# A change to a kernel

A Trainium2 kernel in Tile for eight cores. Each change is traced through the code before it is run; then its result is given, and at the end why.

## The inputs

From the reference program:

~~~python
kernel_name = 'mk_cond_resid_d2_seqx_r4_f5b6bb'
~~~

The reference program's inputs, by name, type and shape, before any split over the cores:

~~~text
x: bfloat16 [16, 256, 256]
cond_1024: bfloat16 [16, 256]
L0_cond_Wx: bfloat16 [256, 1024]
L0_cond_Wh: bfloat16 [256, 1024]
L0_cond_b: bfloat16 [1024]
L1_cond_base_up: bfloat16 [256, 256]
L1_cond_base_down: bfloat16 [256, 256]
L1_cond_ln_gamma: bfloat16 [256]
L1_cond_ln_beta: bfloat16 [256]
L1_cond_W1: bfloat16 [256, 256]
L1_cond_bias1: bfloat16 [256]
L1_cond_W2: bfloat16 [256, 8192]
L1_cond_bias2: bfloat16 [8192]
~~~

## The kernel

This version passes the check below.

~~~python
from concourse import mybir
import concourse.bass as bass
from concourse.masks import make_identity
F = mybir.dt.float32
BF = mybir.dt.bfloat16
AF = mybir.ActivationFunctionType
ALU = mybir.AluOpType
ET = mybir.EngineType
T = 256
RING = 160
CH = 32
L1_CHUNKS = [(0, 128), (128, 64), (192, 32), (224, 16), (240, 16)]
SEND = {"PE": 31, "ACT": 26, "DVE": 28, "POOL": 27}
RECV = {"PE": 29, "ACT": 8, "DVE": 7, "POOL": 35}
INF = 1 << 60
def input_shard_spec():
    m = ("core_a", "core_b", "hbm")
    return {"x": (m, None, None), "cond_1024": (m, None)}
class Op:
    def __init__(self, eng, hold, lat, deps, emit, prio=(0, 0), fill=False, t0=0, opens=None, closes=None, bank=None, window=None, after=()):
        self.eng, self.hold, self.lat = eng, hold, lat
        self.deps = [d for d in deps if d is not None]
        self.after = [d for d in after if d is not None]
        self.emit, self.prio, self.fill = emit, prio, fill
        self.opens, self.closes, self.bank, self.window = opens, closes, bank, window
        self.ready = t0
        self.users = []
        self.start = None
def schedule(ops):
    for n, o in enumerate(ops):
        o.seq, o.ndep = n, len(o.deps) + len(o.after)
        for d in o.deps:
            d.users.append((o, True))
        for d in o.after:
            d.users.append((o, False))
    queue = {e: [] for e in ("PE", "ACT", "DVE", "POOL")}
    free = {e: 0 for e in queue}
    bank_free = {}
    for o in ops:
        if o.ndep == 0:
            queue[o.eng].append(o)
    order, now, left = [], 0, len(ops)
    def bank_ok(o):
        if o.bank is None:
            return True
        b = bank_free.get(o.bank, 0)
        return b <= now and (o.window is None or b == 0 or now <= b + o.window)
    while left:
        progressed = False
        for e, q in queue.items():
            if free[e] > now or not q:
                continue
            best, nxt = None, INF
            for o in q:
                if not o.fill:
                    if o.ready <= now:
                        if best is None or (o.prio, o.seq) < (best.prio, best.seq):
                            best = o
                    else:
                        nxt = min(nxt, o.ready)
            if best is None:
                for o in q:
                    if o.fill and o.ready <= now and now + o.hold <= nxt + 5 and bank_ok(o):
                        if best is None or (o.prio, o.seq) < (best.prio, best.seq):
                            best = o
            if best is None:
                continue
            o = best
            q.remove(o)
            o.start = now
            free[e] = now + o.hold
            order.append(o)
            left -= 1
            progressed = True
            if o.opens is not None:
                bank_free[o.opens] = INF
            if o.closes is not None:
                bank_free[o.closes] = now + o.lat + 60
            for u, data in o.users:
                u.ndep -= 1
                r = now + o.hold if not data or u.eng == e == "PE" else now + o.lat + SEND[e] + RECV[u.eng]
                u.ready = max(u.ready, r)
                if u.ndep == 0:
                    queue[u.eng].append(u)
        if progressed:
            continue
        c = []
        for e, q in queue.items():
            if q and free[e] > now:
                c.append(free[e])
            for o in q:
                if o.ready > now:
                    c.append(o.ready)
        for b in bank_free.values():
            if now < b < INF:
                c.append(b)
        if not c:
            assert any(o.window for q in queue.values() for o in q), "schedule is stuck"
            for q in queue.values():
                for o in q:
                    o.window = None
            continue
        now = min(c)
    return order
def kernel(tc, ins, outs):
    nc = tc.nc
    out = outs[0]
    x, cond = ins["x"], ins["cond_1024"]
    from contextlib import ExitStack
    with ExitStack() as stack:
        sb = stack.enter_context(tc.tile_pool(name="sb", bufs=1))
        ps = stack.enter_context(tc.tile_pool(name="ps", bufs=1, space=bass.MemoryType.PSUM))
        def st(shape, dt, name):
            return sb.tile(shape, dt, name=name)
        xF = st([64, 256], BF, "xF")
        xn = [st([128, 2, 256], BF, f"xn{b}") for b in range(2)]
        wx = st([128, 2, 1024], BF, "wx")
        wh = st([128, 2, 1024], BF, "wh")
        biasm = st([128, 1024], BF, "biasm")
        condn = st([2, 256], BF, "condn")
        gam = st([2, 256], BF, "gam")
        bet = st([2, 256], BF, "bet")
        bd = st([128, 2, 256], BF, "bd")
        bu = st([128, 2, 256], BF, "bu")
        w1 = st([128, 2, 256], BF, "w1")
        b1t = st([128, 2], BF, "b1t")
        w2 = st([128, 2, 8192], BF, "w2")
        b2t = st([128, 4, 2, 8], BF, "b2t")
        ident = st([128, 128], BF, "ident")
        identh = st([128, 128], BF, "identh")
        nc.scalar.preload_act_table_set("sigmoid_and_others")
        xr = x.rearrange("s t d -> t s d")
        nc.sync.dma_start(out=xF[:], in_=x[:, 0:CH, :])
        wxr = ins["L0_cond_Wx"].rearrange("(k p) n -> p k n", p=128)
        whr = ins["L0_cond_Wh"].rearrange("(k p) n -> p k n", p=128)
        nc.scalar.dma_start(out=wx[:, :, 0:512], in_=wxr[:, :, 0:512])
        nc.sync.dma_start(out=wx[:, :, 768:1024], in_=wxr[:, :, 768:1024])
        nc.scalar.dma_start(out=wh[:, :, 0:512], in_=whr[:, :, 0:512])
        nc.sync.dma_start(out=wh[:, :, 768:1024], in_=whr[:, :, 768:1024])
        nc.scalar.dma_start(out=wx[:, :, 512:768], in_=wxr[:, :, 512:768])
        nc.sync.dma_start(out=wh[:, :, 512:768], in_=whr[:, :, 512:768])
        nc.vector.memset(biasm[:].bitcast(F), 0.0)
        nc.gpsimd.dma_start(out=condn[:], in_=cond[:, :])
        make_identity(nc, ident[:])
        nc.gpsimd.dma_start(out=biasm[0:1, :], in_=ins["L0_cond_b"][:].unsqueeze(0))
        for b in range(2):
            nc.sync.dma_start(out=xn[b][:], in_=xr[b * 128:(b + 1) * 128])
        nc.gpsimd.dma_start(out=gam[:], in_=ins["L1_cond_ln_gamma"][:].unsqueeze(0).to_broadcast([2, 256]))
        nc.gpsimd.dma_start(out=bet[:], in_=ins["L1_cond_ln_beta"][:].unsqueeze(0).to_broadcast([2, 256]))
        nc.sync.dma_start(out=w1[:], in_=ins["L1_cond_W1"].rearrange("(k p) n -> p k n", p=128))
        nc.gpsimd.dma_start(out=b1t[:], in_=ins["L1_cond_bias1"].rearrange("(h p) -> p h", p=128))
        nc.sync.dma_start(out=bd[:], in_=ins["L1_cond_base_down"].rearrange("(k p) n -> p k n", p=128))
        nc.sync.dma_start(out=bu[:], in_=ins["L1_cond_base_up"].rearrange("(k p) n -> p k n", p=128))
        w2r = ins["L1_cond_W2"].rearrange("(k p) n -> p k n", p=128)
        for q in range(4):
            nc.sync.dma_start(out=w2[:, :, q * 2048:(q + 1) * 2048], in_=w2r[:, :, q * 2048:(q + 1) * 2048])
        nc.sync.dma_start(out=b2t[:], in_=ins["L1_cond_bias2"].rearrange("(w h p r) -> p w h r", w=4, h=2, p=128))
        mov2 = st([128, CH], BF, "mov2")
        mov4 = st([128, CH], BF, "mov4")
        nc.vector.memset(mov2[:], 2.0)
        nc.vector.memset(mov4[:], 4.0)
        xF2 = st([128, 2, 2 * CH], BF, "xF2")
        xF4 = st([128, 2, 2 * CH], BF, "xF4")
        xT2 = [[st([128, T], BF, f"xT2{s}{k}") for k in range(2)] for s in range(2)]
        xT4 = [[st([128, T], BF, f"xT4{s}{k}") for k in range(2)] for s in range(2)]
        h0g = st([128, 2, 2], BF, "h0g")
        hT = [[st([128, T + 1], BF, f"hT{s}{k}") for k in range(2)] for s in range(2)]
        whg = st([128, 2, 256], BF, "whg")
        GT = [[[st([128, 6], F, f"g{s}{k}{p}") for p in range(2)] for k in range(2)] for s in range(2)]
        TO = [st([128, 2], F, f"to{s}") for s in range(2)]
        JK = [[st([128, 4], F, f"jk{s}{k}") for k in range(2)] for s in range(2)]
        z = [[ps.tile([128, 512], F, name=f"z{s}{k}") for k in range(2)] for s in range(2)]
        zo = ps.tile([128, 512], F, name="zo")
        pL = ps.tile([128, 512], F, name="pL")
        pM, pP = pL[:, 0:256], pL[:, 256:512]
        pT = [ps.tile([128, 512], F, name=f"pT{k}") for k in range(2)]
        yT = [[st([128, T], BF, f"yT{s}{k}") for k in range(2)] for s in range(2)]
        gl = [[st([128, T], BF, f"gl{s}{k}") for k in range(2)] for s in range(2)]
        m1 = [[st([128, 256], BF, f"m1{s}{k}") for k in range(2)] for s in range(2)]
        m2 = [[st([128, 256], BF, f"m2{s}{k}") for k in range(2)] for s in range(2)]
        mine = [st([128, 2, 256], BF, f"mine{c}") for c in range(len(L1_CHUNKS))]
        every = [st([128, 8, 2, 256], BF, f"every{c}") for c in range(len(L1_CHUNKS))]
        for s in range(2):
            for k in range(2):
                for p in range(2):
                    nc.vector.memset(GT[s][k][p][:, 3:5], 1.0)
                nc.vector.memset(GT[s][k][0][:, 5:6], 0.0)
        ops = []
        def add(*a, **k):
            op = Op(*a, **k)
            ops.append(op)
            return op
        def pe(n, deps, emit, **k):
            h = max(27, n / 1.2)
            return add("PE", h, h + 133, deps, emit, **k)
        def act(n, deps, emit, psum=True, **k):
            h = (51 if psum else 93) + n * 0.833
            return add("ACT", h, h + (119 if psum else 109), deps, emit, **k)
        def dve(n, deps, emit, **k):
            h = 66 + n * 1.04
            return add("DVE", h, h + 93, deps, emit, **k)
        started = set()
        def mm(bank, o, lhsT, rhs, start=False):
            if bank is not None:
                start = bank not in started
                started.add(bank)
            nc.tensor.matmul(o, lhsT=lhsT, rhs=rhs, start=start, stop=True, skip_group_check=True)
        def wcol(g, hi):
            return {"i": 0, "f": 256, "o": 512, "g": 768}[g] + hi * 128
        xfirst = []
        for k in range(2):
            def e(k=k):
                nc.tensor.transpose(pT[k][:, 0:32].bitcast(BF), xF[:, k * 128:(k + 1) * 128], ident[0:64, 0:64])
            tr = pe(64, [], e, prio=(-9, 0), t0=2200)
            for dst, f in ((xF2, 2.0), (xF4, 4.0)):
                def e(k=k, dst=dst, f=f):
                    if k == 0:
                        nc.vector.tensor_scalar(dst[:, k, :], pT[k][:, 0:32].bitcast(BF), f, None, op0=ALU.mult)
                    else:
                        nc.scalar.mul(dst[:, k, :], pT[k][:, 0:32].bitcast(BF), f)
                xfirst.append((dve if k == 0 else act)(64, [tr], e, prio=(-9, 0)))
        xf = {(g, k): xfirst[2 * k + (1 if g == "g" else 0)] for g in "ifog" for k in range(2)}
        htr = []
        for k in range(2):
            def e(k=k):
                nc.tensor.transpose(pL[:, k:k + 1].bitcast(BF), condn[:, k * 128:(k + 1) * 128], ident[0:2, 0:2])
            htr.append(pe(2, [], e, prio=(-9, 1), t0=3400))
        h0 = {}
        for k in range(2):
            for s in range(2):
                def e(s=s, k=k):
                    nc.vector.tensor_scalar(hT[s][k][:, 0:1], pL[:, k:k + 1].bitcast(BF)[:, s:s + 1], 2.0, None, op0=ALU.mult)
                h0[(s, k)] = dve(1, htr, e, prio=(-7, s))
        def e():
            nc.vector.tensor_scalar(h0g[:].rearrange("p k s -> p (k s)"), pL[:, 0:2].bitcast(BF), 4.0, None, op0=ALU.mult)
        h0gop = dve(4, htr, e, prio=(-7, 0))
        def e():
            nc.vector.tensor_scalar(whg[:], wh[:, :, 768:1024], 2.0, None, op0=ALU.mult)
        wsc = dve(128, [], e, prio=(-5, 0), t0=4600)
        idh = dve(32, [], lambda: nc.vector.tensor_scalar(identh[:], ident[:], 0.5, None, op0=ALU.mult), prio=(-4, 0), t0=5000)
        xcopy = {}
        xlast = [h0gop] + list(h0.values())
        for b in range(2):
            for s in range(2):
                for k in range(2):
                    def e(b=b, s=s, k=k):
                        nc.tensor.transpose(pL[:, 0:64].bitcast(BF), xn[b][:, s, k * 128:(k + 1) * 128], ident[:])
                    tr = pe(128, xlast, e, prio=(-2, 0), fill=True, t0=9000)
                    def e1(b=b, s=s, k=k):
                        nc.vector.tensor_scalar(xT2[s][k][:, b * 128:(b + 1) * 128], pL[:, 0:64].bitcast(BF), 2.0, None, op0=ALU.mult)
                    xlast = [dve(128, [tr], e1, prio=(-2, 0), fill=True)]
                    for q in range(2):
                        def e2(b=b, s=s, k=k, q=q):
                            nc.scalar.mul(xT4[s][k][:, b * 128 + q * 64:b * 128 + (q + 1) * 64], pL[:, q * 32:(q + 1) * 32].bitcast(BF), 4.0)
                        xlast.append(act(64, [tr], e2, prio=(-2, 0), fill=True))
                    xcopy[(b, s, k)] = xlast
        gate_op = {}
        mul_op = {}
        step_mm = {}
        pre_ops = {}
        opend = [[], []]
        o_op = {}
        def ocols(t, n, s):
            a = (t % 128) * 4
            return zo[:, a:a + 4 * n].rearrange("p (t s m) -> p t s m", s=2, m=2)[:, :, s, :]
        def slot(t):
            return t % RING
        def prefill(c, s):
            t0 = c * CH
            blk = t0 // 128
            first = c == 0
            res = {}
            for bi in (0, 1, 2):
                bank = ("z", s, bi) if bi < 2 else "zo"
                deps0 = [] if first else xcopy[(blk, s, 0)] + xcopy[(blk, s, 1)]
                if bi < 2 and t0 >= RING:
                    def ez(s=s, bi=bi, t0=t0):
                        nc.vector.memset(z[s][bi][:, slot(t0) * 3:(slot(t0) + CH) * 3], 0.0)
                    zz = add("DVE", 7 + 3 * CH * 1.04, 90 + 3 * CH * 1.04, [gate_op[(s, bi, t0 - RING + CH - 1)]], ez, prio=(c, -1), fill=True, bank=bank, window=250)
                    deps0.append(zz)
                if bi == 2 and t0 >= 128:
                    def ez(s=s, t0=t0):
                        nc.vector.memset(ocols(t0, CH, s), 0.0)
                    deps0.append(add("DVE", 7 + 2 * CH * 1.04, 90 + 2 * CH * 1.04, [o_op[(s, t0 - 128 + CH - 1)]], ez, prio=(c, -1), fill=True, bank=bank, window=40))
                todo = [(g, bi) for g in "gif"] if bi < 2 else [("o", 0), ("o", 1)]
                lst = []
                for m, (g, hi) in enumerate(todo):
                    col = wcol(g, hi)
                    for j in range(3):
                        def e(s=s, bi=bi, m=m, g=g, col=col, j=j, t0=t0, bank=bank):
                            if bi < 2:
                                o = z[s][bi][:, slot(t0) * 3:(slot(t0) + CH) * 3].rearrange("p (t m) -> p t m", m=3)[:, :, m]
                            else:
                                o = ocols(t0, CH, s)[:, :, m]
                            if j == 0:
                                mm(bank, o, biasm[:, col:col + 128], (mov4 if g == "g" else mov2)[:])
                            else:
                                if first:
                                    xx = (xF4 if g == "g" else xF2)[:, j - 1, s * CH:(s + 1) * CH]
                                else:
                                    xx = (xT4 if g == "g" else xT2)[s][j - 1][:, t0:t0 + CH]
                                mm(bank, o, wx[:, j - 1, col:col + 128], xx)
                        if bi == 2 and not first:
                            opend[s].append((e, lst, deps0))
                            continue
                        if first:
                            lst.append(pe(CH, [] if j == 0 else [xf[(g, j - 1)]], e, prio=(-6, s), t0=3900 if j == 0 else {"g": 3500, "o": 5000}.get(g, 3100)))
                        else:
                            lst.append(pe(CH, deps0 if j == 0 else lst[-1:], e, prio=(c, 0), fill=True, bank=bank))
                res[bi] = lst
            pre_ops[(c, s)] = res
        hop = {(s, k): h0[(s, k)] for s in range(2) for k in range(2)}
        def step(t, s):
            c = t // CH
            newchunk = t % CH == 0
            grp = {0: [], 1: [], 2: []}
            for k in range(2):
                hd = [hop[(s, k)]]
                if t == 0:
                    hd.append(h0gop)
                    if s == 1:
                        hd.append(gate_op[(0, 1, 0)])
                elif t == 1:
                    hd.append(wsc)
                for hi in range(2):
                    for m, g in enumerate("gif"):
                        def e(k=k, hi=hi, m=m, g=g):
                            col = wcol(g, hi)
                            w, hh = wh[:, k, col:col + 128], hT[s][k][:, t:t + 1]
                            if g == "g":
                                if t == 0:
                                    hh = h0g[:, k, s:s + 1]
                                else:
                                    w = whg[:, k, hi * 128:(hi + 1) * 128]
                            mm(("z", s, hi), z[s][hi][:, slot(t) * 3 + m:slot(t) * 3 + m + 1], w, hh)
                        grp[hi].append(pe(1, hd + (pre_ops[(c, s)][hi] if newchunk else []), e, prio=(t, hi), opens=("z", s, hi), t0=4600 if g == "g" else 4300))
            if opend[s] and t % 2 == 0:
                e, lst, od = opend[s].pop(0)
                lst.append(pe(CH, grp[1][-1:] + lst[-1:] + od, e, prio=(t, 4)))
            for k in range(2):
                for hi in range(2):
                    def e(k=k, hi=hi):
                        col = wcol("o", hi)
                        mm("zo", ocols(t, 1, s)[:, 0, hi:hi + 1], wh[:, k, col:col + 128], hT[s][k][:, t:t + 1])
                    grp[2].append(pe(1, [hop[(s, k)], o_op.get((1 - s, t - 1 + s))] + (pre_ops[(c, s)][2] if newchunk else []), e, prio=(t, 5), opens="zo", t0=5400))
            def eo():
                nc.scalar.activation(TO[s][:], ocols(t, 1, s)[:, 0, :], AF.Tanh, scale=0.25)
            oo = o_op[(s, t)] = act(2, grp[2], eo, prio=(t, 2), closes="zo")
            p = t % 2
            for hi in range(2):
                G, GN = GT[s][hi][p], GT[s][hi][1 - p]
                def eg(hi=hi, G=G):
                    nc.scalar.activation(G[:, 0:3], z[s][hi][:, slot(t) * 3:slot(t) * 3 + 3], AF.Tanh, scale=0.25)
                g = act(3, grp[hi], eg, prio=(t, hi), closes=("z", s, hi))
                gate_op[(s, hi, t)] = g
                def et(hi=hi, G=G, GN=GN):
                    a = G[:]
                    in1 = bass.AP(a.tensor, a.offset, [list(a.ap[0]), [0, 2], [5, 2]])
                    nc.vector.tensor_tensor_reduce(
                        out=JK[s][hi][:].rearrange("p (a b) -> p a b", a=2),
                        in0=G[:, 1:5].rearrange("p (a b) -> p a b", a=2), in1=in1,
                        scale=0.5, scalar=0.0, op0=ALU.mult, op1=ALU.add, accum_out=GN[:, 5:6])
                tt = add("DVE", 81, 170, [g], et, prio=(t, hi))
                th = pT[hi][:, s:s + 1]
                def ec(hi=hi, GN=GN, th=th):
                    nc.scalar.activation(th, GN[:, 5:6], AF.Tanh)
                tcn = add("ACT", 94, 175, [tt, mul_op.get((1 - s, hi, t - 1 + s))], ec, prio=(t, -1))
                def em(hi=hi, th=th):
                    nc.vector.scalar_tensor_tensor(hT[s][hi][:, t + 1:t + 2], TO[s][:, hi:hi + 1], 1.0, th, op0=ALU.add, op1=ALU.mult)
                hop[(s, hi)] = mul_op[(s, hi, t)] = add("DVE", 72, 163, [tcn, oo], em, prio=(t, -1))
        wprio = (1, 0)
        def conditioning():
            f = dict(fill=True, prio=(1.5, 0))
            TB = 30000
            stats = st([2, 6], F, "stats")
            mv = st([2, 2], F, "mv")
            rstd = st([2, 1], F, "rstd")
            mhalf = st([2, 1], F, "mhalf")
            cnf = st([2, 256], F, "cnf")
            cnp = st([128, 256], BF, "cnp")
            cT = st([128, 2, 2], BF, "cT")
            b1f = st([128, 2], F, "b1f")
            u = st([128, 2, 2], F, "u")
            er = st([128, 2, 2], F, "er")
            hid = st([128, 2, 2], BF, "hid")
            AL = [st([128, 4, 32], BF, f"AL{h}") for h in range(2)]
            AR = [st([128, 4, 32], BF, f"AR{h}") for h in range(2)]
            LT = [st([128, 128], BF, f"LT{h}") for h in range(2)]
            RT = [st([128, 256], BF, f"RT{j}") for j in range(4)]
            nc.gpsimd.memset(mhalf[:], -0.5)
            nc.gpsimd.memset(cnp[:], 0.0)
            for h in range(2):
                nc.gpsimd.memset(AL[h][:], 0.0)
                nc.gpsimd.memset(AR[h][:], 0.0)
            for j in range(4):
                nc.gpsimd.memset(RT[j][:], 0.0)
            a = dve(256, [], lambda: nc.vector.bn_stats(out=stats[:], in_=condn[:]), t0=TB, **f)
            a = dve(6, [a], lambda: nc.vector.bn_aggr(out=mv[:], in_=stats[:]), **f)
            a = dve(1, [a], lambda: nc.vector.tensor_scalar(mv[:, 1:2], mv[:, 1:2], 1e-5, None, op0=ALU.add), **f)
            a = add("POOL", 600, 650, [a], lambda: nc.gpsimd.tensor_tensor(rstd[:], mv[:, 1:2], mhalf[:], ALU.pow))
            a = dve(256, [a], lambda: nc.vector.tensor_scalar(cnf[:], condn[:], mv[:, 0:1], rstd[:], op0=ALU.subtract, op1=ALU.mult), **f)
            a = dve(256, [a], lambda: nc.vector.tensor_tensor(cnf[:], cnf[:], gam[:], ALU.mult), **f)
            a = dve(256, [a], lambda: nc.vector.tensor_tensor(cnp[0:2, :], cnf[:], bet[:], ALU.add), **f)
            for h in range(2):
                a = pe(128, [a] + xcopy[(1, 1, 1)], lambda h=h: nc.tensor.transpose(pM[:, 0:64].bitcast(BF), cnp[:, h * 128:(h + 1) * 128], ident[:]), **f)
                a = dve(2, [a], lambda h=h: nc.vector.tensor_copy(cT[:, h, :], pM[:, 0:1].bitcast(BF)), **f)
            for ih in range(2):
                for h in range(2):
                    a = pe(2, [a], lambda ih=ih, h=h: mm(None, pM[:, ih * 2:ih * 2 + 2], w1[:, h, ih * 128:(ih + 1) * 128], cT[:, h, :], start=(h == 0)), **f)
            bb = dve(2, [], lambda: nc.vector.tensor_copy(b1f[:], b1t[:]), t0=TB, **f)
            l = []
            for ih in range(2):
                l.append(dve(2, [a, bb], lambda ih=ih: nc.vector.tensor_scalar(u[:, ih, :], pM[:, ih * 2:ih * 2 + 2], b1f[:, ih:ih + 1], None, op0=ALU.add), **f))
            a = act(4, l, lambda: nc.scalar.activation(er[:], u[:], AF.Erf, scale=0.7071067811865476), psum=False, **f)
            a = dve(4, [a], lambda: nc.vector.scalar_tensor_tensor(hid[:], er[:], 1.0, u[:], op0=ALU.add, op1=ALU.mult), **f)
            pw = pP[:, 0:128].rearrange("p (w h r s) -> p w h r s", w=4, h=2, r=8)
            for w in range(4):
                for h in range(2):
                    for r in range(8):
                        for k in range(2):
                            def e(w=w, h=h, r=r, k=k):
                                c0 = w * 2048 + h * 1024 + r
                                mm(None, pw[:, w, h, r, :], w2[:, k, c0:c0 + 1017:8], hid[:, k, :], start=(k == 0))
                            a = add("PE", 62, 200, [a], e, t0=45000, **f)
            l = []
            for s in range(2):
                for prod, (wl, wr) in enumerate(((2, 3), (1, 0))):
                    j = 2 * s + prod
                    for h in range(2):
                        for dst, w in ((AL, wl), (AR, wr)):
                            def e(dst=dst, w=w, h=h, s=s, j=j):
                                nc.vector.scalar_tensor_tensor(dst[h][:, j, 0:8], pw[:, w, h, :, s], 0.5, b2t[:, w, h, :], op0=ALU.mult, op1=ALU.add)
                            l.append(dve(8, [a], e, **f))
            for h in range(2):
                a = pe(128, l, lambda h=h: nc.tensor.transpose(pM[:, 0:64].bitcast(BF), AL[h][:].rearrange("p a b -> p (a b)"), ident[:]), **f)
                a = dve(128, [a], lambda h=h: nc.vector.tensor_copy(LT[h][:], pM[:, 0:64].bitcast(BF)), **f)
                l.append(a)
                a = pe(128, l, lambda h=h: nc.tensor.transpose(pP[:, 0:64].bitcast(BF), AR[h][:].rearrange("p a b -> p (a b)"), ident[:]), **f)
                for j in range(4):
                    a = dve(128, [a], lambda h=h, j=j: nc.vector.tensor_copy(RT[j][j * 32:j * 32 + 32, h * 128:(h + 1) * 128], pP[j * 32:j * 32 + 32, 0:64].bitcast(BF)), **f)
                l.append(a)
            last = {0: l[-1:]}
            done = {}
            n = 0
            for s in range(2):
                for prod in range(2):
                    j = 2 * s + prod
                    for h in range(2):
                        bank = pL
                        b = 0
                        a = None
                        for q in range(2):
                            cs = slice(q * 128, q * 128 + 128)
                            a = pe(128, l + last[b] + [a], lambda j=j, h=h, cs=cs, q=q: mm(None, bank[:, cs], LT[h][:], RT[j][:, cs], start=q == 0), **f)
                        if prod == 0:
                            for q in range(2):
                                cs = slice(q * 128, q * 128 + 128)
                                a = pe(128, [a], lambda h=h, cs=cs: mm(None, bank[:, cs], ident[:], bd[:, h, cs]), **f)
                        else:
                            for kh in range(2):
                                a = pe(128, [a], lambda h=h, kh=kh, bank=bank: mm(None, bank[:, kh * 128:(kh + 1) * 128], bu[:, kh, h * 128:(h + 1) * 128], ident[:]), **f)
                        dst = (m1 if prod == 0 else m2)[s][h]
                        sc = 0.5
                        src = a
                        a = dve(128, [src], lambda dst=dst, bank=bank, sc=sc: nc.vector.tensor_scalar(dst[:, 0:128], bank[:, 0:128], sc, None, op0=ALU.mult), **f)
                        q2 = [a]
                        for q in range(2, 4):
                            q2.append(act(64, [src], lambda dst=dst, bank=bank, sc=sc, q=q: nc.scalar.mul(dst[:, q * 64:(q + 1) * 64], bank[:, q * 64:(q + 1) * 64], sc), **f))
                        l = q2
                        last[b] = q2
                        done[(prod, s, h)] = q2
                        n += 1
            return done, last
        def send(ci, t0, n, ev):
            def e():
                me, ev_t = mine[ci], every[ci]
                with tc.collective(replica_groups=[list(range(8))], shared_outs=[ev_t[0:n]], sems=1) as cc:
                    (recv,) = cc.sems
                    cc.remote_dma_broadcast_einops(ev_t[0:n].rearrange("p r s k -> p r (s k)"), me[0:n].rearrange("p s k -> p (s k)"), remote_sem=recv, repeat="R p f -> S p R f")
                    cc.wait_inc(recv, 16, acquire=[ev_t[0:n]])
                nc.sync.dma_start(out=out[:, t0:t0 + n, :].rearrange("b t k -> t b k"), in_=ev_t[0:n].rearrange("p r s k -> p (r s) k"))
            add("POOL", 3000, 6000, ev, e)
        def yop(s, k, t0, t1, **f):
            def e():
                nc.vector.tensor_tensor(yT[s][k][:, t0:t1], hT[s][k][:, t0 + 1:t1 + 1], xT2[s][k][:, t0:t1], ALU.add)
            return dve(t1 - t0, [mul_op[(s, k, t1 - 1)]], e, **f)
        def l1_chunk(ci, t0, n, wdone, last):
            f = dict(fill=True, prio=(1000 + ci, 0))
            t1 = t0 + n
            E = st([128, 2, 128], F, f"erf{ci}")
            ev = []
            for s in range(2):
                ys = [yop(s, k, t0, t1, **f) for k in range(2)]
                a = None
                for lh in range(2):
                    for k in range(2):
                        def e(s=s, lh=lh, k=k):
                            mm(None, pM[:, lh * n:(lh + 1) * n], m1[s][k][:, lh * 128:(lh + 1) * 128], yT[s][k][:, t0:t1], start=(k == 0))
                        a = pe(n, [ys[k], a] + last[0] + wdone[(0, s, k)], e, **f)
                gs = []
                for lh in range(2):
                    b = []
                    for q0 in range(0, n, 64):
                        q1 = min(n, q0 + 64)
                        def e(lh=lh, q0=q0, q1=q1):
                            nc.scalar.activation(E[:, lh, q0:q1], pM[:, lh * n + q0:lh * n + q1], AF.Erf, scale=0.7071067811865476)
                        b.append(act(q1 - q0, [a], e, **f))
                    def e2(s=s, lh=lh):
                        nc.vector.scalar_tensor_tensor(gl[s][lh][:, t0:t1], E[:, lh, 0:n], 1.0, pM[:, lh * n:(lh + 1) * n], op0=ALU.add, op1=ALU.mult)
                    gs.append(dve(n, b, e2, **f))
                a = None
                for kh in range(2):
                    for lh in range(2):
                        def e(s=s, kh=kh, lh=lh):
                            mm(None, pP[0:n, kh * 128:(kh + 1) * 128], gl[s][lh][:, t0:t1], m2[s][lh][:, kh * 128:(kh + 1) * 128], start=(lh == 0))
                        a = pe(128, gs + [a] + wdone[(1, s, lh)], e, **f)
                    def e(s=s, kh=kh):
                        mm(None, pP[0:n, kh * 128:(kh + 1) * 128], yT[s][kh][:, t0:t1], identh[:])
                    a = pe(128, [a, idh], e, **f)
                for kh in range(2):
                    def e(s=s, kh=kh):
                        nc.vector.tensor_copy(mine[ci][0:n, s, kh * 128:(kh + 1) * 128], pP[0:n, kh * 128:(kh + 1) * 128])
                    b = dve(128, [a], e, **f)
                    ev.append(b)
                last[0] = [b]
            send(ci, t0, n, ev)
        def l1_tail(ci, t0, n, wdone, last):
            f = dict(prio=(2000, 0))
            t1 = t0 + n
            E = [st([128, 2, n], F, f"erft{s}") for s in range(2)]
            G = [st([128, 2, n], BF, f"glt{s}") for s in range(2)]
            ev = []
            for s in range(2):
                if s == 0:
                    mb, mfree = pL, last[0]
                    ob, ofree = [z[0][0], z[0][1]], [gate_op[(0, 0, T - 1)], gate_op[(0, 1, T - 1)]]
                else:
                    mb, mfree = zo, [o_op[(1, T - 1)]]
                    ob, ofree = [z[1][0], z[1][1]], [gate_op[(1, 0, T - 1)], gate_op[(1, 1, T - 1)]]
                a = []
                for part in range(2):
                    for k in range(2):
                        for lh in range(2):
                            def e(s=s, k=k, lh=lh, part=part, mb=mb):
                                src = hT[s][k][:, t0 + 1:t1 + 1] if part else xT2[s][k][:, t0:t1]
                                mm(None, mb[:, lh * n:(lh + 1) * n], m1[s][k][:, lh * 128:(lh + 1) * 128], src, start=(part == 0 and k == 0 and lh == 0))
                            a = [pe(n, a + (mfree if part == 0 else [mul_op[(s, k, T - 1)]]) + wdone[(0, s, k)], e, **f)]
                ys = [yop(s, k, t0, t1, prio=(2001, 0)) for k in range(2)]
                def e(s=s, mb=mb):
                    nc.scalar.activation(E[s][:].rearrange("p l n -> p (l n)"), mb[:, 0:2 * n], AF.Erf, scale=0.7071067811865476)
                b = act(2 * n, a, e, **f)
                def e(s=s, mb=mb):
                    nc.vector.scalar_tensor_tensor(G[s][:].rearrange("p l n -> p (l n)"), E[s][:].rearrange("p l n -> p (l n)"), 1.0, mb[:, 0:2 * n], op0=ALU.add, op1=ALU.mult)
                g = dve(2 * n, [b], e, **f)
                for kh in range(2):
                    def e(s=s, kh=kh, ob=ob):
                        mm(None, ob[kh][0:n, 0:128], yT[s][kh][:, t0:t1], identh[:], start=True)
                    pe(128, [ys[kh], ofree[kh]], e, prio=(2001, 0))
                for kh in range(2):
                    for lh in range(2):
                        def e(s=s, kh=kh, lh=lh, ob=ob):
                            mm(None, ob[kh][0:n, 0:128], G[s][:, lh, :], m2[s][lh][:, kh * 128:(kh + 1) * 128])
                        a = pe(128, [g] + wdone[(1, s, lh)], e, prio=(2002, 0))
                    def e(s=s, kh=kh, ob=ob):
                        o = mine[ci][0:n, s, kh * 128:(kh + 1) * 128]
                        if kh == 0:
                            nc.vector.tensor_copy(o, ob[kh][0:n, 0:128])
                        else:
                            nc.scalar.copy(o, ob[kh][0:n, 0:128])
                    ev.append((dve if kh == 0 else act)(128, [a], e, prio=(2002, 0)))
            send(ci, t0, n, ev)
        for s in range(2):
            prefill(0, s)
        ndone = {}
        wdone = last = None
        for t in range(T):
            if t % CH == 8 and t // CH + 1 < T // CH:
                for s in range(2):
                    prefill(t // CH + 1, s)
            if t == 12:
                wdone, last = conditioning()
            for s in range(2):
                step(t, s)
            for ci, (t0, n) in enumerate(L1_CHUNKS):
                if t0 + n - 1 == t:
                    (l1_tail if t == T - 1 else l1_chunk)(ci, t0, n, wdone, last)
        order = schedule(ops)
        with tc.manual_schedule(engines={ET.PE, ET.Activation, ET.DVE}):
            for op in order:
                op.emit()
~~~

## The check

Each version is built for the chip and then run in the instruction-level simulator with its race detector on. The run must end, and the outputs must be finite and agree with the reference within bounds. A version can fail by a data race, a semaphore race, a deadlock, NaN or inf, wrong values, a read of memory that it has not written, or a refusal by the build. The simulator fills memory that was never written with NaN and refuses most reads of bytes that still belong to an earlier tile. Tile gives a tile its slot at its first write; tiles of one tag take their slots in the order in which the code first writes them, while other ready work may be reordered; a deadlock over slots is found when the kernel is built. The race detector takes semaphore waits and drains, with what follows from them, as order. Queue order serves between TensorE's matmuls and transposes, except in the row-tile case below; on another engine it does not order a compute instruction's write after an earlier compute instruction's read, whatever the distance. It also counts as data races, when nothing orders them, two engines on one PSUM bank and 32-partition quadrant, reads included; two matmuls from different row tiles of one tiling mode into one bank and quadrant; and two Pool instructions in which different Q7 cores both read or both write the same 16 partitions, the cores being counted from each operand's start partition. A wait on an engine's compute instruction covers its earlier compute instructions. Most reads of SBUF or PSUM bytes last written under another tensor's name are refused, padding included.

## Change 1, to the kernel above

~~~diff
--- before.py
+++ after.py
@@ -112,7 +112,7 @@
         ps = stack.enter_context(tc.tile_pool(name="ps", bufs=1, space=bass.MemoryType.PSUM))
         def st(shape, dt, name):
             return sb.tile(shape, dt, name=name)
-        xF = st([64, 256], BF, "xF")
+        xF = st([CH, 2, 256], BF, "xF")
         xn = [st([128, 2, 256], BF, f"xn{b}") for b in range(2)]
         wx = st([128, 2, 1024], BF, "wx")
         wh = st([128, 2, 1024], BF, "wh")
@@ -130,7 +130,7 @@
         identh = st([128, 128], BF, "identh")
         nc.scalar.preload_act_table_set("sigmoid_and_others")
         xr = x.rearrange("s t d -> t s d")
-        nc.sync.dma_start(out=xF[:], in_=x[:, 0:CH, :])
+        nc.sync.dma_start(out=xF[:], in_=xr[0:CH])
         wxr = ins["L0_cond_Wx"].rearrange("(k p) n -> p k n", p=128)
         whr = ins["L0_cond_Wh"].rearrange("(k p) n -> p k n", p=128)
         nc.scalar.dma_start(out=wx[:, :, 0:512], in_=wxr[:, :, 0:512])
@@ -209,16 +209,18 @@
             return {"i": 0, "f": 256, "o": 512, "g": 768}[g] + hi * 128
         xfirst = []
         for k in range(2):
-            def e(k=k):
-                nc.tensor.transpose(pT[k][:, 0:32].bitcast(BF), xF[:, k * 128:(k + 1) * 128], ident[0:64, 0:64])
-            tr = pe(64, [], e, prio=(-9, 0), t0=2200)
+            tr = []
+            for s in range(2):
+                def e(k=k, s=s):
+                    nc.tensor.transpose(pT[k][:, s * 16:s * 16 + 16].bitcast(BF), xF[:, s, k * 128:(k + 1) * 128], ident[0:CH, 0:CH])
+                tr.append(pe(32, [], e, prio=(-9, 0), t0=2200))
             for dst, f in ((xF2, 2.0), (xF4, 4.0)):
                 def e(k=k, dst=dst, f=f):
                     if k == 0:
                         nc.vector.tensor_scalar(dst[:, k, :], pT[k][:, 0:32].bitcast(BF), f, None, op0=ALU.mult)
                     else:
                         nc.scalar.mul(dst[:, k, :], pT[k][:, 0:32].bitcast(BF), f)
-                xfirst.append((dve if k == 0 else act)(64, [tr], e, prio=(-9, 0)))
+                xfirst.append((dve if k == 0 else act)(64, tr, e, prio=(-9, 0)))
         xf = {(g, k): xfirst[2 * k + (1 if g == "g" else 0)] for g in "ifog" for k in range(2)}
         htr = []
         for k in range(2):
~~~

### Trace

1. The diff, in order.
 - `xF = st([CH, 2, 256], BF, "xF")`: the SBUF tile goes from 64 partitions by 256 bf16 (512 B) to 32 partitions by 512 bf16 (1024 B).
 - `nc.sync.dma_start(out=xF[:], in_=xr[0:CH])`: the load now reads the rearranged view `xr` ("t s d") rather than `x[:, 0:CH, :]`.
 - The transposes: per k, one [64,128] transpose becomes two [32,128] transposes, one per s, into `pT[k][:, s*16:s*16+16].bitcast(BF)` with `ident[0:CH, 0:CH]`.
 - `tr` becomes a list, and the consumers take `tr` as deps in place of `[tr]`.

2. The load. Before, `xF` was [64,256] while `x[:, 0:CH, :]` has shape [2,32,256], a matching element count with partition p = s*32+t. Now `xr` has shape [256,2,256], so `xr[0:CH]` is [32,2,256], equal to the shape of `xF[:]`. Element (t,s,d) lands in partition t, column s*256+d. The same view feeds `xn[b]` through `xr[b * 128:(b + 1) * 128]` into [128,2,256], so the pattern is one that the kernel already loads. The dtype is the same as before: whatever `x` holds, the destination stays BF on the sync queue, and a cast would have applied to the old line as well as to `xn`. Partition comes from dim 0 on the SBUF side, and the last dim is contiguous. All 64 rows of data are written: 32 partitions times 2 rows.

3. Does the transpose read the right slice? `xF[:, s, k * 128:(k + 1) * 128]` is [32,128]: partitions 0..31, step 1, columns s*256+k*128 onward. Transposing gives [128,32]. For k=0,s=0 the columns are 0..127; for k=1,s=1 they are 384..511, the last inside the 512-element row. The identity `ident[0:32, 0:32]` is a 32x32 identity, matching the 32 contraction rows. Its writer is `make_identity(nc, ident[:])`, issued before. Start partition is 0 for both operands.

4. The output. `pT[k]` is [128,512] fp32, one 2 KiB bank. `pT[k][:, 0:16].bitcast(BF)` is 32 bf16 columns, shape [128,32], equal to the transpose's result. For s=1 it is fp32 columns 16..31, that is bytes 64..127. Together they cover bytes 0..127, the same as the old 64 bf16 columns. The consumer reads `pT[k][:, 0:32].bitcast(BF)`, 64 bf16 columns: index s*32+t. The old layout was column = partition of `xF` = s*32+t. The use in the prefill, `[:, j - 1, s * CH:(s + 1) * CH]`, finds s's 32 steps at s*32. Layout agrees.

5. Does the second transpose destroy the first? The Trainium skill's PSUM page says that a transpose of 2-byte elements writes two slots at a time as one aligned word, never accumulates, and clears the bank's has_written bits but not data. Each output has 32 elements, unit step, an even run, and starts at byte 0 or 64, both 4-byte aligned. So each element lands at its own address, and the first transpose's bytes 0..63 stay. Nothing accumulates in `pT` afterward: its other user is `th = pT[hi][:, s:s + 1]`, written by ScalarE.

6. Is the row tile a concern? With K=32, does each transpose sit on a row tile of its own? Both have start partition 0, so both are row tile 0 with 32 rows. The two transposes of one k write the same bank from the same row tile, and TensorE queue order covers writes from one row tile. Across k the banks differ: pT[0] and pT[1].

7. Could another matmul of a different row tile write the same `pT` bank? Searching the writers: `pT` is named in the x transposes, in the two readers and in `th`. No other TensorE write targets it. The old form had 64 rows; the new has 32, and the next PE instructions (the cond transposes with 2 rows into `pL`, the bias matmuls with K=128 into z and zo) go to other banks. `pL` holds the cond transposes with `condn[:, ...]` and `ident[0:2, 0:2]`, K=2, both at row tile 0, untouched by the diff. Different-size tilings overlapping in time on separate banks are not a PSUM bank conflict.

8. Ordering of consumers. For k=0, the DVE `tensor_scalar` ops read the whole 64 columns; for k=1, ScalarE `mul` does. In the scheduler `tr` now has two ops, so `ndep` is 2 for each consumer and each gets both. The list is filled in the inner loop before the `for dst` loop, so both entries exist. `Op.deps` copies the list. Under the manual schedule the emitted order puts both transposes before the readers, so Tile's dependency tracking at emission sees both writes. The read spans both regions, so the semaphore wait covers the later transpose, and a wait on an engine's compute instruction covers its earlier compute instructions.

9. Closures. `def e(k=k, s=s)` binds both. The inner `for s` loop leaves `s` at 1 in the enclosing function, yet is `s` read afterwards unbound? The `htr` emit binds only k; `h0` loops over s itself; later loops define s. The consumer's `e(k=k, dst=dst, f=f)` uses no s. The name `f` is also unchanged. The name `e` is redefined inside the `s` loop, and each op takes its own object.

10. Can the new schedule deadlock or exhaust? Two more PE ops in the list, each with hold max(27, 32/1.2)=27 and t0=2200. Priority (-9,0) ties resolve by seq: k=0,s=0; k=0,s=1; then k=1. The sequence numbers of later ops shift evenly by 2 and keep relative order. `xf = {... xfirst[2 * k + ...]}` still indexes four consumers in order: k=0 xF2, xF4, k=1 xF2, xF4. Modelled times move: the k=1 pair ends at about 2308, as against 2307 before (two holds of 53.3), so the schedule barely moves. Banks with windows are not used by these ops. The order stays topological in any case.

11. The th writes at step 0 into `pT[hi][:, s:s+1]`, column 0 or 1 as fp32, follow reads of the same bytes by DVE or ACT. At t=0, the Tanh depends on gate matmuls, which follow the prefill matmuls that consumed xF2 and xF4; Tile tracks the overlap within the bank as before. Column 0 and 1 are now within the first transpose's output, bytes 0..7, and the reader is the same instruction as earlier, so the WAR edge has the same ends. Partitions are 0..127 in every case.

12. Legality of the bf16 PSUM transpose. Output dtype BF matches input dtype BF. `[:, 16:32].bitcast(BF)` on a 512-wide tile follows the same slice-then-bitcast form as `pL[:, k:k + 1].bitcast(BF)`, where the start is nonzero. SBUF growth is 512 B per partition; the rough sum (w2 32 KiB, every 5×8 KiB, wx and wh 8 KiB, others under 40 KiB) is far below 208 KiB.

13. Weighing. No fault was found in layout, dependency, bank or shape. The riskiest new access is the second transpose into `pT[k][:, 16:32]` beside the first's live output; aligned, even, unit-step words, a transpose that overwrites only its own bytes, and the shared row tile close it. The forecast is a pass with the same values as before.

Verdict before the run: it passes the check (chance of passing: 93 in 100).

### Result

The version passed the check.

## Why change 1 passed

A near version read memory that it had not written, or went out of bounds:

~~~text
concourse.bass_interp.WorkerFailure: Worker process crashed during simulation: 1 (exit code 1), 2 (exit code 1), 3 (exit code 1), 5 (exit code 1), 6 (exit code 1), 7 (exit code 1), 8 (exit code 1)
Worker 1 raised ValueError: xF_100: access pattern [[8192, 2], [1, 8192]] at element offset 0, with 2-byte elements, spans bytes [0, 16384) of each partition, counted from the tensor's first byte there, but the tensor's bytes there are [0, 512). On trn2 a run past the end does not wrap into the next partition: it lands on whatever is allocated after the tensor in the same one. Keep the access inside the tensor, or allocate one tensor that covers the whole range
[cut]
~~~

From that version to this one:

~~~diff
--- before.py
+++ after.py
@@ -113,5 +113,5 @@
         def st(shape, dt, name):
             return sb.tile(shape, dt, name=name)
-        xF = st([64, 256], BF, "xF")
+        xF = st([CH, 2, 256], BF, "xF")
         xn = [st([128, 2, 256], BF, f"xn{b}") for b in range(2)]
         wx = st([128, 2, 1024], BF, "wx")
@@ -131,5 +131,5 @@
         nc.scalar.preload_act_table_set("sigmoid_and_others")
         xr = x.rearrange("s t d -> t s d")
-        nc.sync.dma_start(out=xF[:].rearrange("(s t) d -> s t d", s=2), in_=x[:, 0:CH, :])
+        nc.sync.dma_start(out=xF[:], in_=xr[0:CH])
         wxr = ins["L0_cond_Wx"].rearrange("(k p) n -> p k n", p=128)
         whr = ins["L0_cond_Wh"].rearrange("(k p) n -> p k n", p=128)
@@ -210,7 +210,9 @@
         xfirst = []
         for k in range(2):
-            def e(k=k):
-                nc.tensor.transpose(pT[k][:, 0:32].bitcast(BF), xF[:, k * 128:(k + 1) * 128], ident[0:64, 0:64])
-            tr = pe(64, [], e, prio=(-9, 0), t0=2200)
+            tr = []
+            for s in range(2):
+                def e(k=k, s=s):
+                    nc.tensor.transpose(pT[k][:, s * 16:s * 16 + 16].bitcast(BF), xF[:, s, k * 128:(k + 1) * 128], ident[0:CH, 0:CH])
+                tr.append(pe(32, [], e, prio=(-9, 0), t0=2200))
             for dst, f in ((xF2, 2.0), (xF4, 4.0)):
                 def e(k=k, dst=dst, f=f):
@@ -219,5 +221,5 @@
                     else:
                         nc.scalar.mul(dst[:, k, :], pT[k][:, 0:32].bitcast(BF), f)
-                xfirst.append((dve if k == 0 else act)(64, [tr], e, prio=(-9, 0)))
+                xfirst.append((dve if k == 0 else act)(64, tr, e, prio=(-9, 0)))
         xf = {(g, k): xfirst[2 * k + (1 if g == "g" else 0)] for g in "ifog" for k in range(2)}
         htr = []
~~~

The change could most easily break at the load and at the shared PSUM bytes.

The near version kept a 64-row `xF` and split its partition axis in the destination, `xF[:].rearrange("(s t) d -> s t d", s=2)`. Its dim 0 then stepped 32 rows and its next dim walked whole rows: the message prints `[[8192, 2], [1, 8192]]`, and 8192 is 32 rows of 256 elements. The simulator read the second pair as a 16384-byte run inside one partition, against 512 bytes that the tensor has there. The rule comes from the message, and the Trainium skill's DMA page agrees: on the SBUF side of a DMA the partition comes from dim 0 only, and later steps are applied inside that partition's row.

Here `xF` is `[CH, 2, 256]` and the load is `out=xF[:], in_=xr[0:CH]`. Dim 0 steps one row of 512 elements, s and d stay in the partition, and the permutation sits on the DRAM side.

With s now in the free axis, two transposes per k rebuild the old column order s*32+t. They fill bytes 0..63 and 64..127 of `pT[k]`. By the PSUM page a bf16 transpose clears bits, not data, and aligned even runs land in place, so the first output survives.

The trace in hindsight. The forecast was right. Steps 2, 4 and 5 decided it: partition t in dim 0, column s*32+t, and the two aligned 64-byte ranges in the bank.

Step 2's count holds: 32 partitions times 2 source rows are 64 rows of data.

Step 7 is false in its list of "the next PE instructions": by the `t0` values the first `wx` matmuls of gates i and f on `xF2` (3100) come before the cond transposes (3400) and the bias matmuls (3900). They have K=128 and write the `z` banks, so its conclusion stands.

Step 10's times hold: the old hold is max(27, 64/1.2) = 53.3, so two end at 2306.7, while four holds of 27 end at 2308.

Step 12 is false in "others under 40 KiB": the remaining SBUF tiles come to between 40 and 41.1 KiB per partition. The total, about 121 KiB, is still far below 208 KiB, and the growth of 512 bytes is exact. The pass settles the doubts over row tile, ordering and space for the simulator; chip not run.

To carry over. When a DMA regroups data into SBUF, check that the SBUF side takes its partitions from dim 0 only, with any other split on the DRAM side or in separate DMAs. When one transpose becomes two in a bank, check that the reader's column order and the aligned word ranges still match.
